# A change to a kernel

A Trainium2 kernel in raw Bass. Each change is traced through the code before it is run; then its result is given, and at the end why.

## The inputs

The reference program's inputs, by name, type and shape:

~~~text
x: float32 [8, 1024, 512]
ctx_1024: float32 [8, 1024, 512]
mask_Bx1x1xS2_bf1: bool [8, 1, 1, 1024]
L0_xattn_Wq: float32 [512, 512]
L0_xattn_Wk: float32 [512, 512]
L0_xattn_Wv: float32 [512, 512]
L0_xattn_Wo: float32 [512, 512]
L0_ffn_W_r: float32 [512, 512]
L0_ffn_W_k: float32 [512, 512]
L0_ffn_W_v: float32 [512, 512]
L0_ffn_mu_r: float32 [512]
L0_ffn_mu_k: float32 [512]
~~~

## The kernel

This version passes the check below. Parts that the changes do not touch are left out, as marked.

~~~python
from contextlib import ExitStack
import concourse.bass as bass
from concourse import mybir
from concourse.alu_op_type import AluOpType as ALU
F32 = mybir.dt.float32
F32R = mybir.dt.float32r
U8 = mybir.dt.uint8
ACT = mybir.ActivationFunctionType
B, L, D = 8, 1024, 512
H, DH = 16, 32
P = 128
C = D // P
BLK = 512
NB = L // BLK
TT = BLK // P
HG = P // DH
G = H // HG
QT = L // P
KC = L // P
NG = B * G
STACK = 3 * DH + 1
EPS = 1e-5
SCALE = float(1.0 / DH ** 0.5)
MASKED = float(2.0 ** 120)
# ... lines 25 to 36 left out
def prepare_weights(nc, tag, weights, halves, ident, identity_made, first, mask=None, mask_rows=None):
    with ExitStack() as ctx:
        nat = [ctx.enter_context(nc.sbuf_tensor(f"{tag}_nat{k}", [P, C, D], F32)) for k in range(len(weights))]
        banks = [ctx.enter_context(nc.psum_tensor(f"{tag}_bank{k}", [P, D], F32)) for k in range(4)]
        loaded = [ctx.enter_context(nc.semaphore(f"{tag}_loaded{k}")) for k in range(len(weights))]
        transposed = ctx.enter_context(nc.semaphore(f"{tag}_transposed"))
        high_made = ctx.enter_context(nc.semaphore(f"{tag}_high"))
        low_made = ctx.enter_context(nc.semaphore(f"{tag}_low"))
        if mask is not None:
            mask_in = ctx.enter_context(nc.sbuf_tensor("mask_in", [B, L], U8))
            mask_row = ctx.enter_context(nc.sbuf_tensor("mask_row", [B, L], F32R))
            mask_loaded = ctx.enter_context(nc.semaphore("mask_loaded"))
            mask_made = ctx.enter_context(nc.semaphore("mask_made"))
            mask_stored = ctx.enter_context(nc.semaphore("mask_stored"))
        block = ctx.enter_context(nc.Block())
        @block.sync
        def _(sp):
            for k, w in enumerate(weights):
                sp.dma_start(nat[k][:], w.rearrange("(o p) c -> p o c", p=P)).then_inc(loaded[k], 16)
            if mask is not None:
                sp.dma_start(mask_in[:], mask.rearrange("b x y k -> (b x y) k")).then_inc(mask_loaded, 16)
                sp.wait_ge(mask_made, 1)
                for g in range(G):
                    sp.dma_start(mask_rows.rearrange("(b g) k -> g b k", g=G)[g],
                                 mask_row[:].bitcast(F32)).then_inc(mask_stored, 16)
                sp.wait_ge(mask_stored, 16 * G)
        @block.gpsimd
        def _(pool):
            if first:
                make_identity(nc, ident, identity_made)
        @block.tensor
        def _(pe):
            pe.wait_ge(identity_made, 2)
            for k in range(len(weights)):
                pe.wait_ge(loaded[k], 16)
                for c in range(C):
                    n = k * C + c
                    if n >= 4:
                        pe.wait_ge(low_made, n - 3)
                    for o in range(C):
                        last = nc.tensor.transpose(banks[n % 4][:, o * P:(o + 1) * P],
                                                   nat[k][:, o, c * P:(c + 1) * P], ident[:])
                    last.then_inc(transposed, 1)
        @block.scalar
        def _(act):
            for k in range(len(weights)):
                for c in range(C):
                    n = k * C + c
                    act.wait_ge(transposed, n + 1)
                    nc.scalar.activation(halves[k][0][:, c, :], banks[n % 4][:], ACT.Copy).then_inc(high_made, 1)
        @block.vector
        def _(dve):
            for k in range(len(weights)):
                for c in range(C):
                    n = k * C + c
                    dve.wait_ge(high_made, n + 1)
                    nc.vector.tensor_tensor(halves[k][1][:, c, :], banks[n % 4][:],
                                            halves[k][0][:, c, :].bitcast(F32), ALU.subtract).then_inc(low_made, 1)
            if mask is not None:
                dve.wait_ge(mask_loaded, 16)
                nc.vector.tensor_scalar(mask_row[:], mask_in[:], MASKED, -MASKED, ALU.mult, ALU.add).then_inc(mask_made, 1)
def project(nc, x, ctx_in, wq, wk, wv, ident, q_half, k_half, v_rows, q_scale=SCALE):
    with ExitStack() as ctx:
        def sb(name, shape, dt=F32):
            return ctx.enter_context(nc.sbuf_tensor("a_" + name, shape, dt))
        def sem(name):
            return ctx.enter_context(nc.semaphore("a_" + name))
# ... lines 104 to 115 left out
        t_bank = [ctx.enter_context(nc.psum_tensor(f"a_t{k}", [P, BLK], F32)) for k in range(2)]
        p_bank = [ctx.enter_context(nc.psum_tensor(f"a_p{k}", [P, BLK], F32)) for k in range(6)]
        x_loaded = [sem(f"x_loaded{j}") for j in range(NB)]
        c_loaded = [sem(f"c_loaded{j}") for j in range(NB)]
        PB = 3 * C
# ... lines 121 to 139 left out
        def _(sp):
            def load_x(i, j):
                sp.dma_start(x_in[j][:], x[i, j * BLK:(j + 1) * BLK, :].rearrange("(t p) c -> p t c", p=P)
                             ).then_inc(x_loaded[j], 16)
            def load_c(i, j):
                sp.dma_start(c_in[j][:], ctx_in[i, j * BLK:(j + 1) * BLK, :].rearrange("(t p) c -> p t c", p=P)
                             ).then_inc(c_loaded[j], 16)
            def store(i, j):
                n = NB * i + j
                for first, out, half, stored in ((0, q_out, q_half, q_stored), (C, k_out, k_half, k_stored)):
                    sp.wait_ge(bank_free, n * PB + (6 + first + C))
                    for s in range(2):
                        sp.dma_start(half[s][i, :, :, j * BLK:(j + 1) * BLK], out[s][:].bitcast(F32)
                                     ).then_inc(stored, 16)
                sp.wait_ge(bank_free, n * PB + (6 + PB))
                for g in range(G):
                    sp.dma_start(v_rows[i, g, :, j * TT:(j + 1) * TT, :], v_out[:, :, g * P:(g + 1) * P]
                                 ).then_inc(v_stored, 16)
            for j in range(NB):
                load_x(0, j)
                load_c(0, j)
            with sp.Fori(0, B - 1) as i:
                for j in range(NB):
                    sp.wait_ge(c_turned, (NB * i + j) * C + C)
                    load_c(i + 1, j)
                    sp.wait_ge(x_turned, (NB * i + j) * C + C)
                    load_x(i + 1, j)
                    store(i, j)
            for j in range(NB):
                store(B - 1, j)
            sp.wait_ge(q_stored, 32 * (NB * B + 1))
            sp.wait_ge(k_stored, 32 * (NB * B + 1))
            sp.wait_ge(v_stored, 16 * G * (NB * B + 1))
        @block.tensor
        def _(pe):
            def turn(src, i, j, before, turned):
                for c in range(C):
                    pe.wait_ge(t_free, (NB * i + j) * 2 * C + (before + c + 1))
                    for tt in range(TT):
                        last = nc.tensor.transpose(t_bank[c % 2][:, tt * P:(tt + 1) * P],
                                                   src[:, tt, c * P:(c + 1) * P], ident[:])
                    last.then_inc(turned, 1)
            def turn_x(i, j):
                pe.wait_ge(normalised, (NB * i + j) + 1)
                turn(x_in[j], i, j, 0, x_turned)
            def turn_c(i, j):
                pe.wait_ge(c_loaded[j], i * 16 + 16)
                turn(c_in[j], i, j, C, c_turned)
            def stage(i, j, ahead):
                n = NB * i + j
                turn_c(i, j)
                for first, w, src in ((0, wq, xT), (C, wk, cT)):
                    pe.wait_ge(t_free, n * 2 * C + (2 + C + first))
                    for o in range(C):
                        pe.wait_ge(bank_free, n * PB + (first + o + 1))
                        products(nc, p_bank[(first + o) % 6][:], lambda s, c: w[s][:, c, o * P:(o + 1) * P],
                                 lambda s, c: src[s][:, c, :]).then_inc(projected, 1)
                if ahead:
                    turn_x(*ahead)
                for tt in range(TT):
                    pe.wait_ge(bank_free, n * PB + (2 * C + tt + 1))
                    products(nc, p_bank[(2 * C + tt) % 6][:], lambda s, c: cT[s][:, c, tt * P:(tt + 1) * P],
                             lambda s, c: wv[s][:, c, :]).then_inc(projected, 1)
            turn_x(0, 0)
            with pe.Fori(0, B - 1) as i:
                stage(i, 0, (i, 1))
                stage(i, 1, (i + 1, 0))
            stage(B - 1, 0, (B - 1, 1))
            stage(B - 1, 1, None)
        @block.gpsimd
        def _(pool):
            nc.gpsimd.memset(power[:], -0.5).then_inc(power_made, 1)
            pool.wait_ge(power_made, 1)
            with pool.Fori(0, NB * B) as n:
                pool.wait_ge(variance_made, n + 1)
                nc.gpsimd.tensor_tensor(rstd[:], variance[:], power[:], ALU.pow).then_inc(rstd_made, 1)
        @block.scalar
        def _(act):
            act.sem_inc(q_stored, 32)
            act.sem_inc(k_stored, 32)
            def split_high(i, j, dst, turned):
                for c in range(C):
                    act.wait_ge(turned, (NB * i + j) * C + (c + 1))
                    nc.scalar.activation(dst[:, c, :], t_bank[c % 2][:], ACT.Copy).then_inc(turned_high, 1)
            def stage(i, j, ahead):
                n = NB * i + j
                split_high(i, j, cT[0], c_turned)
                for out, stored, first, scale in ((q_out, q_stored, 0, SCALE), (k_out, k_stored, C, 1.0)):
                    act.wait_ge(stored, n * 32 + 32)
                    for o in range(C):
                        act.wait_ge(projected, n * PB + (first + o + 1))
                        nc.scalar.activation(out[0][:, o, :], p_bank[(first + o) % 6][:], ACT.Copy, scale=scale
                                             ).then_inc(out_high, 1)
                if ahead:
                    split_high(*ahead, xT[0], x_turned)
            split_high(0, 0, xT[0], x_turned)
            with act.Fori(0, B - 1) as i:
                stage(i, 0, (i, 1))
                stage(i, 1, (i + 1, 0))
            stage(B - 1, 0, (B - 1, 1))
            stage(B - 1, 1, None)
        @block.vector
        def _(dve):
# ... lines 243 to 245 left out
            def moments_of(i, j):
# ... lines 247 to 256 left out
                dve.wait_ge(moments_made, n + 1)
                nc.vector.tensor_scalar(variance[:], moments[:, :, 1], EPS, None, ALU.add).then_inc(variance_made, 1)
            def normalise(i, j):
                dve.wait_ge(rstd_made, (NB * i + j) + 1)
# ... lines 261 to 264 left out
            def split_low(i, j, before, dst):
                for c in range(C):
                    dve.wait_ge(turned_high, (NB * i + j) * 2 * C + (before + c + 1))
                    nc.vector.tensor_tensor(dst[1][:, c, :], t_bank[c % 2][:], dst[0][:, c, :].bitcast(F32),
                                            ALU.subtract).then_inc(t_free, 1)
            def stage(i, j, ahead):
                n = NB * i + j
# ... lines 272 to 296 left out
def attend(nc, q_half, k_half, v_rows, mask_rows, inverse_rows, ident, attended):
    with ExitStack() as ctx:
        def sb(name, shape, dt=F32):
            return ctx.enter_context(nc.sbuf_tensor("b_" + name, shape, dt))
        def sem(name):
            return ctx.enter_context(nc.semaphore("b_" + name))
        U = KC * HG
        HALVES = 2 * HG * QT
        M0, M1, TURN = 3, 28, 28
        SUMS, INVERT, DIVIDE = 4, 12, TURN
        RING = 4
        ADDED = 6
        A = HG * (ADDED - 1)
        W = HG * L // P
        q_stack = [sb(f"q_stack{p}", [STACK + 2, HG, L], F32R) for p in range(2)]
        k_stack = [sb(f"k_stack{p}", [STACK + 2, HG, L], F32R) for p in range(2)]
        v_in = [sb(f"v_in{p}", [P, KC, P]) for p in range(2)]
        prob = [sb(f"prob{k}", [P, HG, L]) for k in range(RING)]
        acc = [sb(f"acc{p}", [P, HG, L]) for p in range(2)]
        neg_max = sb("neg_max", [P, HG * QT, 2])
        neg_row_max = sb("neg_row_max", [P, HG * QT])
        max_half = [sb(f"max_half{s}", [HG * QT, P], F32R) for s in range(2)]
        ones_block = sb("ones_block", [P, DH])
        sums = sb("sums", [P, L])
        sums_in = sb("sums_in", [P, W])
        inverse = sb("inverse", [P, W])
        inverse_wide = sb("inverse_wide", [P, L])
        raw = sb("raw", [P, L])
        result = [sb(f"result{p}", [P, L]) for p in range(2)]
        m_bank = [ctx.enter_context(nc.psum_tensor(f"b_m{k}", [P, BLK], F32)) for k in range(2)]
        score = [ctx.enter_context(nc.psum_tensor(f"b_score{k}", [P, L], F32)) for k in range(2)]
        out_bank = ctx.enter_context(nc.psum_tensor("b_out", [P, L], F32))
        ones_made = sem("ones_made")
        ones_set = sem("ones_set")
        block_made = sem("block_made")
        head_loaded = [[sem(f"head_loaded{p}_{h}") for h in range(HG)] for p in range(2)]
        v_loaded = [sem(f"v_loaded{p}") for p in range(2)]
        m_filled = sem("m_filled")
        m_free = sem("m_free")
        row_max_made = sem("row_max_made")
        max_high = sem("max_high")
        max_set = sem("max_set")
        scored = sem("scored")
        exp_made = sem("exp_made")
        gathered = sem("gathered")
        pool_added = sem("pool_added")
        sums_moved = sem("sums_moved")
        inverse_made = sem("inverse_made")
        inverse_stored = sem("inverse_stored")
        inverse_loaded = sem("inverse_loaded")
# ... lines 347 to 350 left out
        def uses(first, last):
            found = []
            for u in range(U):
                if not last and M0 <= u < M1:
                    found += [(u, "half", n) for n in range(HALVES * (u - M0) // (M1 - M0), HALVES * (u - M0 + 1) // (M1 - M0))]
                if not first and u in (SUMS, SUMS + 1):
                    found.append((u, "sums", u - SUMS))
                if not last and u == TURN:
                    found.append((u, "turn", 0))
            return found
        START = [(0, "half", n) for n in range(HALVES)] + [(0, "turn", 0)]
        FIRST, MIDDLE, LAST, END = uses(True, False), uses(False, False), uses(False, True), [
            (0, "sums", 0), (0, "sums", 1)]
        def used(g, plan):
            if plan is START:
                return 0
            if plan is FIRST:
                return len(START)
            before = len(START) + len(FIRST) - len(MIDDLE)
            return g * len(MIDDLE) + (before + (len(LAST) - len(MIDDLE) if plan is END else 0))
        def slot(p, plan, n):
            g = 2 - p if plan is MIDDLE else NG - 1 if plan is LAST else NG if plan is END else 0
            return (used(g, plan) + n) % 2
        def read(g, plan, kind):
            return used(g, plan) + (2 + max(n for n, use in enumerate(plan) if use[1] == kind) + 1)
        def filled(g, plan, kind):
            return read(g, plan, kind) - 2
        def groups(eng, group):
            group(0, 0, FIRST)
            with eng.Fori(0, NG // 2 - 1) as i:
                group(i * 2 + 1, 1, MIDDLE)
                group(i * 2 + 2, 0, MIDDLE)
            group(NG - 1, 1, LAST)
        LOADS = 7
        @block.sync
        def _(sp):
            def load_head(g, p, h):
                done = head_loaded[p][h]
                for stack, half, order in ((q_stack, q_half, (0, 0, 1)), (k_stack, k_half, (0, 1, 0))):
                    for r, s in enumerate(order):
                        sp.dma_start(stack[p][r * DH:(r + 1) * DH, h, :].bitcast(F32), half[s][g, h * DH:(h + 1) * DH, :]
                                     ).then_inc(done, 16)
                sp.dma_start(k_stack[p][STACK - 1:STACK, h, :].bitcast(F32), mask_rows[g].rearrange("(a k) -> a k", a=1)
                             ).then_inc(done, 16)
            def load_v(g, p):
                sp.dma_start(v_in[p][:], v_rows[g]).then_inc(v_loaded[p], 16)
            def set_maxima(g, p, plan):
                sp.wait_ge(m_free, read(g if plan is START else g - 1, plan, "turn"))
                for s in range(2):
                    sp.dma_start(q_stack[p][STACK + s:STACK + s + 1, :, :].bitcast(F32), max_half[s][:].bitcast(F32)
                                 ).then_inc(max_set, 16)
            def spread_inverse(g, plan):
                sp.wait_ge(m_free, read(g + 1, plan, "sums"))
                for h in range(HG):
                    sp.dma_start(sums_in[h * DH:(h + 1) * DH, :], sums[h * DH:h * DH + 1, :]).then_inc(sums_moved, 16)
                sp.wait_ge(inverse_made, g + 1)
                sp.dma_start(inverse_rows[g].rearrange("h (a w) -> (h a) w", w=W), inverse[:]).then_inc(inverse_stored, 16)
                sp.wait_ge(inverse_stored, g * 16 + 16)
                sp.wait_ge(divided, g + 1)
                for h in range(HG):
                    sp.dma_start(inverse_wide[h * DH:(h + 1) * DH, :],
                                 inverse_rows[g, h:h + 1, :].broadcast_to([DH, L])).then_inc(inverse_loaded, 16)
            def store(g, p):
                sp.wait_ge(divided, g + 2)
                sp.dma_start(attended[g], result[p][:]).then_inc(stored[p], 16)
            def group(g, p, plan):
                if plan is not FIRST:
                    if plan is MIDDLE:
                        sp.wait_ge(scored, g * U)
                        for h in range(HG):
                            load_head(g + 1, 1 - p, h)
                        sp.wait_ge(gathered, g * (2 * KC) + 2 * RING)
                        load_v(g + 1, 1 - p)
                    spread_inverse(g - 1, plan)
                if plan is not LAST:
                    set_maxima(g + 1, 1 - p, plan)
                if plan is not FIRST:
                    store(g - 1, 1 - p)
            sp.wait_ge(ones_made, 1)
            for p in range(2):
                for stack, first, rows in ((q_stack, STACK - 1, 1), (k_stack, STACK, 2)):
                    sp.dma_start(stack[p][first:first + rows, :, :].bitcast(F32),
                                 prob[0][0:rows, :, :]).then_inc(ones_set, 16)
            for p in range(2):
                for h in range(HG):
                    load_head(p, p, h)
                load_v(p, p)
            set_maxima(0, 0, START)
            groups(sp, group)
            spread_inverse(NG - 1, END)
            store(NG - 1, 1)
            for p in range(2):
                sp.wait_ge(stored[p], 16 * (NG // 2 + 1))
        @block.tensor
        def _(pe):
            def unit(g, p, u):
                if u == 0:
                    pe.wait_ge(max_set, g * 32 + 32)
                h, kc = u % HG, u // HG
                for half in range(2):
                    last = nc.tensor.matmul(score[u % 2][:, half * BLK:(half + 1) * BLK], k_stack[p][:, h, kc * P:(kc + 1) * P],
                                            q_stack[p][:, h, half * BLK:(half + 1) * BLK], start=True, stop=True)
                last.then_inc(scored, 1)
            def gather(g, p, kc, half):
                if kc == 0 and half == 0:
                    pe.wait_ge(raw_made, g + 1)
                    pe.wait_ge(v_loaded[p], (g - p) * 8 + 16)
                pe.wait_ge(exp_made, g * U + (kc * HG + HG))
                for h in range(HG):
                    last = nc.tensor.matmul(out_bank[h * DH:(h + 1) * DH, half * BLK:(half + 1) * BLK],
                                            v_in[p][:, kc, h * DH:(h + 1) * DH], prob[kc % RING][:, h, half * BLK:(half + 1) * BLK],
                                            start=kc == 0, stop=kc == KC - 1, tile_position=(0, h * DH))
                last.then_inc(gathered, 1)
            def m_use(g, p, plan, n):
                _, kind, k = plan[n]
                bank = m_bank[slot(p, plan, n)]
                pe.wait_ge(m_free, used(g, plan) + (n + 1))
                if kind == "half":
                    after, q = (g, p) if plan is START else (g + 1, 1 - p), k // 2
                    h, qt = q // QT, q % QT
                    if k % (2 * QT) == 0:
                        pe.wait_ge(head_loaded[after[1]][h], (after[0] - after[1]) * (8 * LOADS) + 16 * LOADS)
                    last = nc.tensor.matmul(bank[:], q_stack[after[1]][0:STACK, h, qt * P:(qt + 1) * P],
                                            k_stack[after[1]][0:STACK, h, k % 2 * BLK:(k % 2 + 1) * BLK], start=True, stop=True)
                elif kind == "turn":
                    pe.wait_ge(row_max_made, g + (1 if plan is START else 2))
                    last = nc.tensor.transpose(bank[0:HG * QT, 0:P], neg_row_max[:], ident[:])
                else:
                    pe.wait_ge(pool_added, (g + 1) * A)
                    parts = [acc[1 - p]] + [prob[kc % RING] for kc in range(ADDED, KC)]
                    for r, part in enumerate(parts):
                        for h in range(HG):
                            last = nc.tensor.matmul(bank[h * DH:(h + 1) * DH, :], ones_block[:], part[:, h, k * BLK:(k + 1) * BLK],
                                                    start=r == 0, stop=r == len(parts) - 1, tile_position=(0, h * DH))
                last.then_inc(m_filled, 1)
            def group(g, p, plan):
                for u in range(U):
                    here = [n for n, use in enumerate(plan) if use[0] == u]
                    for n in here[:1]:
                        m_use(g, p, plan, n)
                    if u + 2 < U:
                        pe.wait_ge(exp_made, g * U + (u + 1))
                        unit(g, p, u + 2)
                    elif plan is not LAST:
                        pe.wait_ge(exp_made, g * U + (u + 1))
                        unit(g + 1, 1 - p, u + 2 - U)
                    for n in here[1:]:
                        m_use(g, p, plan, n)
                    if u % 4 in (1, 3):
                        if u > 4:
                            gather(g, p, u // 4 - 1, u % 4 // 2)
                        elif plan is not FIRST:
                            gather(g - 1, 1 - p, KC - 1, u % 4 // 2)
            pe.sem_inc(gathered, 2 * RING)
            pe.wait_ge(block_made, 1)
            pe.wait_ge(ones_set, 64)
            for n in range(len(START)):
                m_use(0, 0, START, n)
            unit(0, 0, 0)
            unit(0, 0, 1)
            groups(pe, group)
            gather(NG - 1, 1, KC - 1, 0)
            gather(NG - 1, 1, KC - 1, 1)
# ... lines 514 to 516 left out
        def _(pool):
            nc.gpsimd.memset(prob[0][0:2, :, :], 1.0).then_inc(ones_made, 1)
            nc.gpsimd.memset(ones_block[:], 1.0).then_inc(block_made, 1)
            pool.sem_inc(pool_added, A)
            def group(g, p, plan):
                if plan is not FIRST:
                    pool.wait_ge(m_filled, filled(g - 1, MIDDLE, "sums"))
                for kc in range(1, ADDED):
                    for h in range(HG):
                        pool.wait_ge(exp_made, g * U + (kc * HG + h + 1))
                        if kc > 1:
                            pool.wait_ge(pool_added, (g + 1) * A + (HG * (kc - 2) + h + 1))
                        nc.gpsimd.tensor_tensor(acc[p][:, h, :], prob[0][:, h, :] if kc == 1 else acc[p][:, h, :],
                                                prob[kc % RING][:, h, :], ALU.add).then_inc(pool_added, 1)
            groups(pool, group)
        @block.scalar
        def _(act):
            act.sem_inc(raw_made, 1)
            act.wait_ge(ones_set, 64)
            def maxima_high(g, p, plan):
                act.wait_ge(m_filled, read(g if plan is START else g - 1, plan, "turn") - 2)
                if plan is not START:
                    act.wait_ge(max_set, g * 32)
                nc.scalar.activation(max_half[0][:], m_bank[slot(p, plan, len(plan) - 1)][0:HG * QT, 0:P], ACT.Copy
                                     ).then_inc(max_high, 1)
            def group(g, p, plan):
                for u in range(U):
                    h, kc = u % HG, u // HG
                    act.wait_ge(scored, g * U + (u + 1))
                    if h == 0:
                        act.wait_ge(gathered, g * (2 * KC) + (2 * kc + 2))
                    if kc >= RING:
                        act.wait_ge(pool_added, (g + 1) * A + (HG * (max(kc - RING, 1) - 1) + h + 1))
                    elif kc + KC - RING < ADDED:
                        act.wait_ge(pool_added, g * A + (HG * (kc + KC - RING - 1) + h + 1))
                    elif plan is not FIRST and h == 0:
                        act.wait_ge(m_filled, filled(g, plan, "sums"))
                    nc.scalar.activation(prob[kc % RING][:, h, :], score[u % 2][:], ACT.Exp).then_inc(exp_made, 1)
                    if plan is not FIRST and u == 5:
                        act.wait_ge(divided, g)
                        act.wait_ge(gathered, g * (2 * KC) + 2 * RING)
                        nc.scalar.activation(raw[:], out_bank[:], ACT.Copy).then_inc(raw_made, 1)
                    if plan is not LAST and u == TURN + 1:
                        maxima_high(g + 1, p, plan)
            maxima_high(0, 0, START)
            groups(act, group)
            act.wait_ge(divided, NG)
            act.wait_ge(gathered, NG * (2 * KC) + 2 * RING)
            nc.scalar.activation(raw[:], out_bank[:], ACT.Copy).then_inc(raw_made, 1)
        @block.vector
        def _(dve):
            dve.sem_inc(m_free, 2)
            dve.sem_inc(divided, 1)
            dve.sem_inc(sums_moved, 16)
            for p in range(2):
                dve.sem_inc(stored[p], 16)
            def m_use(g, p, plan, n):
                _, kind, k = plan[n]
                bank = m_bank[slot(p, plan, n)]
                dve.wait_ge(m_filled, used(g, plan) + (n + 1))
                if kind == "half":
                    nc.vector.tensor_reduce(neg_max[:, k // 2, k % 2:k % 2 + 1], bank[:], mybir.AxisListType.X, ALU.max,
                                            negate=True).then_inc(m_free, 1)
                    if k == HALVES - 1:
                        dve.wait_ge(m_free, used(g, plan) + (2 + n + 1))
                        nc.vector.tensor_tensor(neg_row_max[:], neg_max[:, :, 0], neg_max[:, :, 1], ALU.min
                                                ).then_inc(row_max_made, 1)
                elif kind == "turn":
                    dve.wait_ge(max_high, g + (1 if plan is START else 2))
                    nc.vector.tensor_tensor(max_half[1][:], bank[0:HG * QT, 0:P], max_half[0][:].bitcast(F32), ALU.subtract
                                            ).then_inc(m_free, 1)
                else:
                    if k == 0:
                        dve.wait_ge(sums_moved, (g - 1) * 64 + 16)
                    nc.vector.tensor_copy(sums[:, k * BLK:(k + 1) * BLK], bank[:]).then_inc(m_free, 1)
            def invert(g):
                dve.wait_ge(sums_moved, g * 64 + 64 + 16)
                nc.vector.reciprocal(inverse[:], sums_in[:]).then_inc(inverse_made, 1)
            def divide(g, p):
                dve.wait_ge(stored[p], (g - p) * 8 + 16)
                dve.wait_ge(raw_made, g + 2)
                dve.wait_ge(inverse_loaded, g * 64 + 64)
                nc.vector.tensor_tensor(result[p][:], raw[:], inverse_wide[:], ALU.mult).then_inc(divided, 1)
            def group(g, p, plan):
                for u in range(U):
                    for n, use in enumerate(plan):
                        if use[0] == u:
                            m_use(g, p, plan, n)
                    if plan is not FIRST and u == INVERT:
                        invert(g - 1)
                    if plan is not FIRST and u == DIVIDE:
                        divide(g - 1, 1 - p)
            for n in range(len(START)):
                m_use(0, 0, START, n)
            groups(dve, group)
            for n in range(len(END)):
                m_use(NG, 0, END, n)
            invert(NG - 1)
            divide(NG - 1, 1)
def finish(nc, x, attended, mu, wo, wr, wk, wv, ident, out):
    with ExitStack() as ctx:
        def sb(name, shape, dt=F32):
            return ctx.enter_context(nc.sbuf_tensor("c_" + name, shape, dt))
        def sem(name):
            return ctx.enter_context(nc.semaphore("c_" + name))
# ... lines 622 to 626 left out
        part = [sb(f"part{c}", [P, BLK]) for c in range(3)]
# ... lines 628 to 641 left out
        t_bank = [ctx.enter_context(nc.psum_tensor(f"c_t{k}", [P, BLK], F32)) for k in range(2)]
        a_bank = [ctx.enter_context(nc.psum_tensor(f"c_a{k}", [P, BLK], F32)) for k in range(2)]
        v_bank = [ctx.enter_context(nc.psum_tensor(f"c_v{k}", [P, BLK], F32)) for k in range(4)]
# ... lines 645 to 681 left out
        def _(sp):
            def load_a(i, j):
                sp.dma_start(a_in[:], attended[i, :, :, j * BLK:(j + 1) * BLK].rearrange("g p t -> p g t")
                             ).then_inc(a_loaded, 16)
            def load_x(i, j):
                sp.dma_start(x1[j][:], x[i, j * BLK:(j + 1) * BLK, :].rearrange("(t p) c -> p t c", p=P)
                             ).then_inc(x_loaded[j], 16)
            def stage(i, j, after):
                n = NB * i + j
                if after:
                    sp.wait_ge(a_high, n + 2)
                    sp.wait_ge(a_low, n + 2)
                    load_a(*after)
                sp.wait_ge(final_made, n * TT + 2 * TT)
                sp.dma_start(out[i, j * BLK:(j + 1) * BLK, :].rearrange("(t p) c -> p t c", p=P), final[:]
                             ).then_inc(stored, 16)
                if after:
                    load_x(*after)
            for k in range(2):
                sp.dma_start(mus[k][:], mu[k].rearrange("(c p) -> p c", p=P), allow_slow_non_contiguous=True).then_inc(mu_loaded, 16)
            load_a(0, 0)
            load_x(0, 0)
            load_x(0, 1)
            sp.wait_ge(a_high, 1)
            sp.wait_ge(a_low, 1)
            load_a(0, 1)
            with sp.Fori(0, B - 1) as i:
                stage(i, 0, (i + 1, 0))
                stage(i, 1, (i + 1, 1))
            stage(B - 1, 0, None)
            stage(B - 1, 1, None)
            sp.wait_ge(stored, 16 * (NB * B + 1))
        @block.gpsimd
        def _(pool):
            nc.gpsimd.memset(power[:], -0.5).then_inc(power_made, 1)
            pool.wait_ge(power_made, 1)
            with pool.Fori(0, NB * B) as n:
                pool.wait_ge(a_high, n + 1)
                nc.gpsimd.tensor_tensor(a_half[1][:], a_in[:], a_half[0][:].bitcast(F32), ALU.subtract).then_inc(a_low, 1)
                pool.wait_ge(variance_made, n + 1)
                nc.gpsimd.tensor_tensor(rstd[:], variance[:], power[:], ALU.pow).then_inc(rstd_made, 1)
        @block.tensor
        def _(pe):
            def attention_out(n, before):
                pe.wait_ge(a_low, n + 1)
                for tt in range(TT):
                    pe.wait_ge(v_free, n * (2 * TT) + (before + tt + 1))
                    products(nc, v_bank[tt][:], lambda s, c: a_half[s][:, c, tt * P:(tt + 1) * P],
                             lambda s, c: wo[s][:, c, :]).then_inc(o_done, 1)
            def turn(n):
                pe.wait_ge(normalised, n + 1)
                for c in range(C):
                    pe.wait_ge(t_free, n * C + (c + 1))
                    for tt in range(TT):
                        last = nc.tensor.transpose(t_bank[c % 2][:, tt * P:(tt + 1) * P], xn[:, tt, c * P:(c + 1) * P], ident[:])
                    last.then_inc(turned, 1)
            def stage(n, ahead):
                pe.wait_ge(mix_low, n * (2 * C) + C)
                for o in range(C):
                    pe.wait_ge(a_free, n * (C + TT) + (o + 1))
                    products(nc, a_bank[o % 2][:], lambda s, c: wk[s][:, c, o * P:(o + 1) * P],
                             lambda s, c: xk[s][:, c, :]).then_inc(k_done, 1)
                if ahead:
                    attention_out(n + 1, -TT)
                pe.wait_ge(mix_low, n * (2 * C) + 2 * C)
                for tt in range(TT):
                    pe.wait_ge(a_free, n * (C + TT) + (C + tt + 1))
                    products(nc, a_bank[tt % 2][:], lambda s, c: xr[s][:, c, tt * P:(tt + 1) * P],
                             lambda s, c: wr[s][:, c, :]).then_inc(r_done, 1)
                if ahead:
                    turn(n + 1)
                pe.wait_ge(kact_low, n * C + 2 * C)
                for tt in range(TT):
                    pe.wait_ge(v_free, n * (2 * TT) + ((2 if ahead else 1) * TT + tt + 1))
                    products(nc, v_bank[tt][:], lambda s, c: kact[s][:, c, tt * P:(tt + 1) * P],
                             lambda s, c: wv[s][:, c, :]).then_inc(v_done, 1)
            attention_out(0, 0)
            turn(0)
            with pe.Fori(0, NB * B - 1) as n:
                stage(n, True)
            stage(NB * B - 1, False)
        @block.scalar
        def _(act):
            def a_split(n, first=False):
                act.wait_ge(a_loaded, n * 16 + 16)
                if not first:
                    act.wait_ge(o_done, n * TT)
                nc.scalar.activation(a_half[0][:], a_in[:], ACT.Copy).then_inc(a_high, 1)
            def turned_copy(n):
                act.wait_ge(carried, n + 1)
                for c in range(C):
                    act.wait_ge(turned, n * C + (c + 1))
                    nc.scalar.activation(xT[:, c, 1:1 + BLK], t_bank[c % 2][:], ACT.Copy).then_inc(t_free, 1)
            def mix_split(n, k):
                for c in range(C):
                    act.wait_ge(mix_made, n * (2 * C) + (k * C + c + 1))
                    nc.scalar.activation((xk, xr)[k][0][:, c, :], mixed[c][:], ACT.Copy).then_inc(mix_high, 1)
            def square_high(n, o):
                act.wait_ge(square_made, n * C + (o + 1))
                nc.scalar.activation(kact[0][:, o, :], act_sq[o][:], ACT.Copy).then_inc(kact_high, 1)
            def stage(n, ahead):
                if ahead:
                    a_split(n + 1)
                for o in range(C):
                    act.wait_ge(k_done, n * C + (o + 1))
                    act.wait_ge(kact_low, n * C + (o + 1))
                    nc.scalar.activation(act_sq[o][:], a_bank[o % 2][:], ACT.Relu).then_inc(a_free, 1)
                    if o:
                        square_high(n, o - 1)
                square_high(n, C - 1)
                act.wait_ge(final_made, n * TT + TT)
                for tt in range(TT):
                    act.wait_ge(r_done, n * TT + (tt + 1))
                    nc.scalar.activation(gate[:, tt, :], a_bank[tt % 2][:], ACT.Sigmoid).then_inc(a_free, 1)
                if ahead:
                    turned_copy(n + 1)
                    mix_split(n + 1, 0)
                    mix_split(n + 1, 1)
            a_split(0, first=True)
            turned_copy(0)
            mix_split(0, 0)
            mix_split(0, 1)
            with act.Fori(0, NB * B - 1) as n:
                stage(n, True)
            stage(NB * B - 1, False)
# ... lines 807 to 849 left out
                def whole(c):
                    dve.wait_ge(part_made, m + (c + 1))
                    nc.vector.scalar_tensor_tensor(mixed[c][:], xT[:, c, 1:1 + BLK], mus[1 - k][:, c:c + 1], part[c % 3][:],
                                                   ALU.mult, ALU.add).then_inc(mix_made, 1)
# ... lines 854 to 872 left out
                def square(o):
                    dve.wait_ge(a_free, n * (C + TT) + (2 + o + 1))
                    nc.vector.tensor_tensor(act_sq[o][:], act_sq[o][:], act_sq[o][:], ALU.mult).then_inc(square_made, 1)
# ... lines 876 to 907 left out
def block_program(nc, x, context, mask, wq, wk, wv, wo, wr, wkf, wvf, mu_r, mu_k, out):
    q_half = [nc.dram_tensor(f"q_half{s}", (B, G, P, L), F32) for s in range(2)]
    k_half = [nc.dram_tensor(f"k_half{s}", (B, G, P, L), F32) for s in range(2)]
    v_rows = nc.dram_tensor("v_rows", (B, G, P, KC, P), F32)
    mask_rows = nc.dram_tensor("mask_rows", (NG, L), F32)
    inverse_rows = nc.dram_tensor("inverse_rows", (NG, HG, L), F32)
    attended = nc.dram_tensor("attended", (NG, P, L), F32)
    with ExitStack() as ctx:
        ident = ctx.enter_context(nc.sbuf_tensor("ident", [P, P], F32))
        identity_made = ctx.enter_context(nc.semaphore("identity_made"))
        with ExitStack() as scope:
            w = [[scope.enter_context(nc.sbuf_tensor(f"qkv_w{k}_{s}", [P, C, D], F32R)) for s in range(2)] for k in range(3)]
# ... lines 920 to 927 left out
        with ExitStack() as scope:
            w = [[scope.enter_context(nc.sbuf_tensor(f"ork_w{k}_{s}", [P, C, D], F32R)) for s in range(2)] for k in range(4)]
# ... lines 930 to 932 left out
_INS = ['x', 'ctx_1024', 'mask_Bx1x1xS2_bf1', 'L0_xattn_Wq', 'L0_xattn_Wk', 'L0_xattn_Wv', 'L0_xattn_Wo',
        'L0_ffn_W_r', 'L0_ffn_W_k', 'L0_ffn_W_v', 'L0_ffn_mu_r', 'L0_ffn_mu_k']
def kernel(**inputs):
# ... lines 936 to 941 left out
    for name in _INS:
        a = _np.ascontiguousarray(inputs[name])
        arrays[f"in_{name}_dram"] = a
        args.append(nc.dram_tensor(f"in_{name}_dram", a.shape, _mybir.dt.from_np(a.dtype), kind="ExternalInput").ap())
    args.append(nc.dram_tensor("out_0_dram", (8, 1024, 512), _mybir.dt.float32, kind="ExternalOutput").ap())
# ... lines 947 to 950 left out
~~~

## The check

Each version is built for the chip and then run in the instruction-level simulator with its race detector on. The run must end, and the outputs must be finite and agree with the reference within bounds. A version can fail by a data race, a semaphore race, a deadlock, NaN or inf, wrong values, a read of memory that it has not written, or a refusal by the build. The simulator fills memory that was never written with NaN and refuses most reads of bytes that still belong to an earlier tile. The race detector takes semaphore waits and drains, with what follows from them, as order. Queue order serves between TensorE's matmuls and transposes, except in the row-tile case below; on another engine it does not order a compute instruction's write after an earlier compute instruction's read, whatever the distance. It also counts as data races, when nothing orders them, two engines on one PSUM bank and 32-partition quadrant, reads included; two matmuls from different row tiles of one tiling mode into one bank and quadrant; and two Pool instructions in which different Q7 cores both read or both write the same 16 partitions, the cores being counted from each operand's start partition. A wait on an engine's compute instruction covers its earlier compute instructions. Most reads of SBUF or PSUM bytes last written under another tensor's name are refused, padding included.

## Change 1, to the kernel above

~~~diff
--- before.py
+++ after.py
@@ -301,8 +301,8 @@
         def sem(name):
             return ctx.enter_context(nc.semaphore("b_" + name))
         U = KC * HG
-        HALVES = 2 * HG * QT
-        M0, M1, TURN = 3, 28, 28
+        TILES = HG * QT
+        M0, M1, TURN = 3, 27, 27
         SUMS, INVERT, DIVIDE = 4, 12, TURN
         RING = 4
         ADDED = 6
@@ -313,9 +313,8 @@
         v_in = [sb(f"v_in{p}", [P, KC, P]) for p in range(2)]
         prob = [sb(f"prob{k}", [P, HG, L]) for k in range(RING)]
         acc = [sb(f"acc{p}", [P, HG, L]) for p in range(2)]
-        neg_max = sb("neg_max", [P, HG * QT, 2])
-        neg_row_max = sb("neg_row_max", [P, HG * QT])
-        max_half = [sb(f"max_half{s}", [HG * QT, P], F32R) for s in range(2)]
+        neg_max = sb("neg_max", [P, TILES])
+        max_half = [sb(f"max_half{s}", [TILES, P], F32R) for s in range(2)]
         ones_block = sb("ones_block", [P, DH])
         sums = sb("sums", [P, L])
         sums_in = sb("sums_in", [P, W])
@@ -323,8 +322,8 @@
         inverse_wide = sb("inverse_wide", [P, L])
         raw = sb("raw", [P, L])
         result = [sb(f"result{p}", [P, L]) for p in range(2)]
-        m_bank = [ctx.enter_context(nc.psum_tensor(f"b_m{k}", [P, BLK], F32)) for k in range(2)]
-        score = [ctx.enter_context(nc.psum_tensor(f"b_score{k}", [P, L], F32)) for k in range(2)]
+        m_bank = [ctx.enter_context(nc.psum_tensor(f"b_m{k}", [P, L], F32)) for k in range(2)]
+        score = [ctx.enter_context(nc.psum_tensor(f"b_score{k}", [P, BLK], F32)) for k in range(2)]
         out_bank = ctx.enter_context(nc.psum_tensor("b_out", [P, L], F32))
         ones_made = sem("ones_made")
         ones_set = sem("ones_set")
@@ -333,13 +332,13 @@
         v_loaded = [sem(f"v_loaded{p}") for p in range(2)]
         m_filled = sem("m_filled")
         m_free = sem("m_free")
-        row_max_made = sem("row_max_made")
         max_high = sem("max_high")
         max_set = sem("max_set")
         scored = sem("scored")
         exp_made = sem("exp_made")
         gathered = sem("gathered")
         pool_added = sem("pool_added")
+        last_added = sem("last_added")
         sums_moved = sem("sums_moved")
         inverse_made = sem("inverse_made")
         inverse_stored = sem("inverse_stored")
@@ -352,13 +351,13 @@
             found = []
             for u in range(U):
                 if not last and M0 <= u < M1:
-                    found += [(u, "half", n) for n in range(HALVES * (u - M0) // (M1 - M0), HALVES * (u - M0 + 1) // (M1 - M0))]
+                    found += [(u, "tile", n) for n in range(TILES * (u - M0) // (M1 - M0), TILES * (u - M0 + 1) // (M1 - M0))]
                 if not first and u in (SUMS, SUMS + 1):
                     found.append((u, "sums", u - SUMS))
                 if not last and u == TURN:
                     found.append((u, "turn", 0))
             return found
-        START = [(0, "half", n) for n in range(HALVES)] + [(0, "turn", 0)]
+        START = [(0, "tile", n) for n in range(TILES)] + [(0, "turn", 0)]
         FIRST, MIDDLE, LAST, END = uses(True, False), uses(False, False), uses(False, True), [
             (0, "sums", 0), (0, "sums", 1)]
         def used(g, plan):
@@ -416,7 +415,7 @@
             def group(g, p, plan):
                 if plan is not FIRST:
                     if plan is MIDDLE:
-                        sp.wait_ge(scored, g * U)
+                        sp.wait_ge(scored, g * (2 * U))
                         for h in range(HG):
                             load_head(g + 1, 1 - p, h)
                         sp.wait_ge(gathered, g * (2 * KC) + 2 * RING)
@@ -443,19 +442,17 @@
                 sp.wait_ge(stored[p], 16 * (NG // 2 + 1))
         @block.tensor
         def _(pe):
-            def unit(g, p, u):
-                if u == 0:
+            def unit(g, p, u, half):
+                if u == 0 and half == 0:
                     pe.wait_ge(max_set, g * 32 + 32)
                 h, kc = u % HG, u // HG
-                for half in range(2):
-                    last = nc.tensor.matmul(score[u % 2][:, half * BLK:(half + 1) * BLK], k_stack[p][:, h, kc * P:(kc + 1) * P],
-                                            q_stack[p][:, h, half * BLK:(half + 1) * BLK], start=True, stop=True)
-                last.then_inc(scored, 1)
+                nc.tensor.matmul(score[half][:], k_stack[p][:, h, kc * P:(kc + 1) * P],
+                                 q_stack[p][:, h, half * BLK:(half + 1) * BLK], start=True, stop=True).then_inc(scored, 1)
             def gather(g, p, kc, half):
                 if kc == 0 and half == 0:
                     pe.wait_ge(raw_made, g + 1)
                     pe.wait_ge(v_loaded[p], (g - p) * 8 + 16)
-                pe.wait_ge(exp_made, g * U + (kc * HG + HG))
+                pe.wait_ge(exp_made, g * (2 * U) + (2 * (kc * HG + HG) + half - 1))
                 for h in range(HG):
                     last = nc.tensor.matmul(out_bank[h * DH:(h + 1) * DH, half * BLK:(half + 1) * BLK],
                                             v_in[p][:, kc, h * DH:(h + 1) * DH], prob[kc % RING][:, h, half * BLK:(half + 1) * BLK],
@@ -465,37 +462,38 @@
                 _, kind, k = plan[n]
                 bank = m_bank[slot(p, plan, n)]
                 pe.wait_ge(m_free, used(g, plan) + (n + 1))
-                if kind == "half":
-                    after, q = (g, p) if plan is START else (g + 1, 1 - p), k // 2
-                    h, qt = q // QT, q % QT
-                    if k % (2 * QT) == 0:
+                if kind == "tile":
+                    after = (g, p) if plan is START else (g + 1, 1 - p)
+                    h, qt = k // QT, k % QT
+                    if qt == 0:
                         pe.wait_ge(head_loaded[after[1]][h], (after[0] - after[1]) * (8 * LOADS) + 16 * LOADS)
-                    last = nc.tensor.matmul(bank[:], q_stack[after[1]][0:STACK, h, qt * P:(qt + 1) * P],
-                                            k_stack[after[1]][0:STACK, h, k % 2 * BLK:(k % 2 + 1) * BLK], start=True, stop=True)
+                    for half in range(2):
+                        last = nc.tensor.matmul(bank[:, half * BLK:(half + 1) * BLK],
+                                                q_stack[after[1]][0:STACK, h, qt * P:(qt + 1) * P],
+                                                k_stack[after[1]][0:STACK, h, half * BLK:(half + 1) * BLK], start=True, stop=True)
                 elif kind == "turn":
-                    pe.wait_ge(row_max_made, g + (1 if plan is START else 2))
-                    last = nc.tensor.transpose(bank[0:HG * QT, 0:P], neg_row_max[:], ident[:])
+                    pe.wait_ge(m_free, used(g, plan) + (n + 2))
+                    last = nc.tensor.transpose(bank[0:TILES, 0:P], neg_max[:], ident[:])
                 else:
+                    pe.wait_ge(last_added, g * HG)
                     pe.wait_ge(pool_added, (g + 1) * A)
-                    parts = [acc[1 - p]] + [prob[kc % RING] for kc in range(ADDED, KC)]
-                    for r, part in enumerate(parts):
+                    for r, part in enumerate((prob[ADDED % RING], acc[1 - p])):
                         for h in range(HG):
-                            last = nc.tensor.matmul(bank[h * DH:(h + 1) * DH, :], ones_block[:], part[:, h, k * BLK:(k + 1) * BLK],
-                                                    start=r == 0, stop=r == len(parts) - 1, tile_position=(0, h * DH))
+                            last = nc.tensor.matmul(bank[h * DH:(h + 1) * DH, 0:BLK], ones_block[:], part[:, h, k * BLK:(k + 1) * BLK],
+                                                    start=r == 0, stop=r == 1, tile_position=(0, h * DH))
                 last.then_inc(m_filled, 1)
             def group(g, p, plan):
                 for u in range(U):
                     here = [n for n, use in enumerate(plan) if use[0] == u]
-                    for n in here[:1]:
-                        m_use(g, p, plan, n)
-                    if u + 2 < U:
-                        pe.wait_ge(exp_made, g * U + (u + 1))
-                        unit(g, p, u + 2)
-                    elif plan is not LAST:
-                        pe.wait_ge(exp_made, g * U + (u + 1))
-                        unit(g + 1, 1 - p, u + 2 - U)
-                    for n in here[1:]:
-                        m_use(g, p, plan, n)
+                    cut = (len(here) + 1) // 2
+                    for half in range(2):
+                        pe.wait_ge(exp_made, g * (2 * U) + (2 * u + half + 1))
+                        if u + 1 < U:
+                            unit(g, p, u + 1, half)
+                        elif plan is not LAST:
+                            unit(g + 1, 1 - p, 0, half)
+                        for n in (here[cut:] if half else here[:cut]):
+                            m_use(g, p, plan, n)
                     if u % 4 in (1, 3):
                         if u > 4:
                             gather(g, p, u // 4 - 1, u % 4 // 2)
@@ -506,8 +504,8 @@
             pe.wait_ge(ones_set, 64)
             for n in range(len(START)):
                 m_use(0, 0, START, n)
-            unit(0, 0, 0)
-            unit(0, 0, 1)
+            unit(0, 0, 0, 0)
+            unit(0, 0, 0, 1)
             groups(pe, group)
             gather(NG - 1, 1, KC - 1, 0)
             gather(NG - 1, 1, KC - 1, 1)
@@ -523,7 +521,7 @@
                     pool.wait_ge(m_filled, filled(g - 1, MIDDLE, "sums"))
                 for kc in range(1, ADDED):
                     for h in range(HG):
-                        pool.wait_ge(exp_made, g * U + (kc * HG + h + 1))
+                        pool.wait_ge(exp_made, g * (2 * U) + 2 * (kc * HG + h + 1))
                         if kc > 1:
                             pool.wait_ge(pool_added, (g + 1) * A + (HG * (kc - 2) + h + 1))
                         nc.gpsimd.tensor_tensor(acc[p][:, h, :], prob[0][:, h, :] if kc == 1 else acc[p][:, h, :],
@@ -537,12 +535,11 @@
                 act.wait_ge(m_filled, read(g if plan is START else g - 1, plan, "turn") - 2)
                 if plan is not START:
                     act.wait_ge(max_set, g * 32)
-                nc.scalar.activation(max_half[0][:], m_bank[slot(p, plan, len(plan) - 1)][0:HG * QT, 0:P], ACT.Copy
+                nc.scalar.activation(max_half[0][:], m_bank[slot(p, plan, len(plan) - 1)][0:TILES, 0:P], ACT.Copy
                                      ).then_inc(max_high, 1)
             def group(g, p, plan):
                 for u in range(U):
                     h, kc = u % HG, u // HG
-                    act.wait_ge(scored, g * U + (u + 1))
                     if h == 0:
                         act.wait_ge(gathered, g * (2 * KC) + (2 * kc + 2))
                     if kc >= RING:
@@ -551,7 +548,10 @@
                         act.wait_ge(pool_added, g * A + (HG * (kc + KC - RING - 1) + h + 1))
                     elif plan is not FIRST and h == 0:
                         act.wait_ge(m_filled, filled(g, plan, "sums"))
-                    nc.scalar.activation(prob[kc % RING][:, h, :], score[u % 2][:], ACT.Exp).then_inc(exp_made, 1)
+                    for half in range(2):
+                        act.wait_ge(scored, g * (2 * U) + (2 * u + half + 1))
+                        nc.scalar.activation(prob[kc % RING][:, h, half * BLK:(half + 1) * BLK], score[half][:], ACT.Exp
+                                             ).then_inc(exp_made, 1)
                     if plan is not FIRST and u == 5:
                         act.wait_ge(divided, g)
                         act.wait_ge(gathered, g * (2 * KC) + 2 * RING)
@@ -574,21 +574,23 @@
                 _, kind, k = plan[n]
                 bank = m_bank[slot(p, plan, n)]
                 dve.wait_ge(m_filled, used(g, plan) + (n + 1))
-                if kind == "half":
-                    nc.vector.tensor_reduce(neg_max[:, k // 2, k % 2:k % 2 + 1], bank[:], mybir.AxisListType.X, ALU.max,
-                                            negate=True).then_inc(m_free, 1)
-                    if k == HALVES - 1:
-                        dve.wait_ge(m_free, used(g, plan) + (2 + n + 1))
-                        nc.vector.tensor_tensor(neg_row_max[:], neg_max[:, :, 0], neg_max[:, :, 1], ALU.min
-                                                ).then_inc(row_max_made, 1)
+                if kind == "tile":
+                    nc.vector.tensor_reduce(neg_max[:, k:k + 1], bank[:], mybir.AxisListType.X, ALU.max, negate=True
+                                            ).then_inc(m_free, 1)
                 elif kind == "turn":
                     dve.wait_ge(max_high, g + (1 if plan is START else 2))
-                    nc.vector.tensor_tensor(max_half[1][:], bank[0:HG * QT, 0:P], max_half[0][:].bitcast(F32), ALU.subtract
+                    nc.vector.tensor_tensor(max_half[1][:], bank[0:TILES, 0:P], max_half[0][:].bitcast(F32), ALU.subtract
                                             ).then_inc(m_free, 1)
                 else:
                     if k == 0:
                         dve.wait_ge(sums_moved, (g - 1) * 64 + 16)
-                    nc.vector.tensor_copy(sums[:, k * BLK:(k + 1) * BLK], bank[:]).then_inc(m_free, 1)
+                    nc.vector.tensor_copy(sums[:, k * BLK:(k + 1) * BLK], bank[:, 0:BLK]).then_inc(m_free, 1)
+            def add_last(g):
+                dve.wait_ge(gathered, g * (2 * KC) + (2 * RING + 2 * (ADDED + 1)))
+                for h in range(HG):
+                    dve.wait_ge(exp_made, g * (2 * U) + 2 * ((KC - 1) * HG + h + 1))
+                    nc.vector.tensor_tensor(prob[ADDED % RING][:, h, :], prob[ADDED % RING][:, h, :], prob[(KC - 1) % RING][:, h, :],
+                                            ALU.add).then_inc(last_added, 1)
             def invert(g):
                 dve.wait_ge(sums_moved, g * 64 + 64 + 16)
                 nc.vector.reciprocal(inverse[:], sums_in[:]).then_inc(inverse_made, 1)
@@ -598,6 +600,8 @@
                 dve.wait_ge(inverse_loaded, g * 64 + 64)
                 nc.vector.tensor_tensor(result[p][:], raw[:], inverse_wide[:], ALU.mult).then_inc(divided, 1)
             def group(g, p, plan):
+                if plan is not FIRST:
+                    add_last(g - 1)
                 for u in range(U):
                     for n, use in enumerate(plan):
                         if use[0] == u:
@@ -609,6 +613,7 @@
             for n in range(len(START)):
                 m_use(0, 0, START, n)
             groups(dve, group)
+            add_last(NG - 1)
             for n in range(len(END)):
                 m_use(NG, 0, END, n)
             invert(NG - 1)
~~~

### Trace

1. The hunks in order.
- Constants: `TILES = 32` replaces `HALVES = 64`; M1 and TURN go from 28 to 27, and DIVIDE follows TURN.
- SBUF: `neg_max` becomes [P,32] and `neg_row_max` goes.
- PSUM: `m_bank` becomes 2 x [P,1024], `score` 2 x [P,512].
- Semaphores: `row_max_made` goes, `last_added` comes.
- `uses`/`START`: 32 "tile" entries instead of 64 halves.
- SP: the `scored` wait is scaled to 2U.
- PE: `unit` takes one half, `scored` counts halves, gather's `exp_made` threshold changes, tile uses fill two banks, turn waits on `m_free`, and sums reads `prob[2]` and `acc`.
- PE group: the order of units and uses within u changes.
- Pool: the `exp_made` wait is scaled.
- ACT: two half exps per unit.
- DVE: one reduce over 1024 columns per tile; the new `add_last` adds `prob[3]` into `prob[2]` in place.

2. PSUM space. `m_bank` takes 2 x 4 KiB, `score` 2 x 2 KiB, `out_bank` 4 KiB: 16 KiB, exactly 8 banks. Each matmul still writes 512 fp32, one bank. The reduce reads 1024 fp32 over two banks; the Trainium skill's advanced-details page says one instruction may read several PSUM banks. SBUF shrinks.

3. Bank bookkeeping. START has 33 entries, FIRST 33, MIDDLE 32+2+1 = 35, LAST 2. `used(g, MIDDLE)` = 31+35g: g=1 gives 66 = 33+33. LAST at g=31 gives 1116 = 66+30*35. END gives 31+35*32-33 = 1118 = 1116+2. Does `slot` keep its parity with g replaced by 2-p? MIDDLE's length is odd, so parity follows g's parity, and p=1 goes with odd g. It holds.

4. Order of uses. At u=4 the plan has tile 1 then sums 0; at u=5, tiles 2, 3, then sums 1. PE issues `here[:cut]` in half 0 and `here[cut:]` in half 1, preserving the order that DVE walks. Use n waits `m_free >= used+n+1`; with the initial 2, uses through n-2 are freed, so the earlier user of the same bank pair is finished.

5. Turn. Can the transpose read `neg_max` before the last reduce lands? `pe.wait_ge(m_free, used(g, plan) + (n + 2))`: in START n=32, value 34 = 2+32, all reduces done. In MIDDLE n=34, every earlier use is freed. That replaces `row_max_made`. The next reduce overwriting `neg_max` waits for a later `m_filled`, which covers the turn on PE. ACT's read of the bank precedes DVE's through `max_high`, so the two engines do not overlap there.

6. Score pipeline. `scored` and `exp_made` both number (g,u,half) as 64g+2u+half+1. Initially units (0,half) give 2. PE at u=0, half 0 waits exp 1, then writes `score[0]` for u=1; half 1 waits exp 2 and writes `score[1]`. At u=31 it waits 64g+63 and 64g+64 and writes group g+1's unit 0. ACT waits the matching `scored` before each read. No bank is shared at once.

7. Gather. For kc=0, half 0 the wait is 64g+7, which is u=3, half 0; half 1 waits 64g+8. Each reads only its own half of all four heads, so the bytes are complete. Pool waits 2*(kc*4+h+1), both halves of that head. SP's `scored >= 64g` means all units of group g-1 are complete before the other stack is reloaded.

8. `add_last(g)` writes `prob[2]`, which holds kc=6. Has gather finished reading it? The wait is 16g+8+14; the start offset is 8 and kc 0..6 contribute 14, so yes. Are the operands written? `exp_made >= 64g+2*(28+h+1)` covers both halves of kc=7, head h, and ACT's earlier kc=6 exps. Pool's older read of `prob[2]` at kc=2 is ordered: ACT's kc=6 exp waits `pool_added` at 4+h+1 within that group, before the exp DVE waits for. Gather kc=7 and DVE both only read `prob[3]`.

9. Sums. PE in group g waits `last_added >= g*4`, the count after `add_last(g-1)`, and `(g+1)*A` for acc: the initial 20 plus g groups of 20. Pool covers kc 0..5, DVE kc 6 and 7, so each block is counted once. The start flag is on `prob[2]`, stop on acc, four column quadrants each, only in 0:512 of the pair; DVE copies `bank[:, 0:BLK]`, all of it written.

10. Reuse of `prob[2]` and `prob[3]` by ACT in group g. For kc=2 and kc=3, h=0 it waits `filled(g, plan, "sums")`, the second sums use, which follows PE's wait on `last_added`; DVE's write and both its reads are thus ordered. Gather readers are covered: kc=2 waits 16g+6 = 8+16(g-1)+14, kc=3 waits 16g+8. Heads 1..3 come after in ACT's stream.

11. Does `add_last` at the head of DVE's group form a cycle? It needs PE's u=31 gather of g-1 and ACT's u=31 exps. PE's u=31 first needs `max_set` for group g, from SP after DVE's turn use at u=27, already behind DVE. DVE's divide at 27 needs `inverse_loaded` from SP, which precedes `set_maxima`, and `raw_made` from ACT's u=5. None waits on `add_last`. PE's u=4 sums then needs `last_added`; ACT needs sums only at u=8, while PE reaches u=5 on exps through u=5.

12. PE's tiles at u=3 need `head_loaded`, issued after `scored >= 64g`, met at u=30 of the previous group, and ahead of SP's `gathered` wait. The turn at u=27 lets ACT reach u=28: unit (28,half) is issued after exp (27,half), and `maxima_high` then sees the turn filled. No cycle appears.

13. Last trip. `add_last(31)` waits gathered 518 and exp up to 2048, both reached in LAST; END sums would need `last_added` 128 = 32*4. The PE lines issuing END are left out; `m_use(NG,0,...)` on DVE implies acc[1], group 31's buffer.

14. Legality. The DVE add has two fp32 SBUF inputs from partition 0, which avoids the skill's quadrant hang. The reduce output [P,1] is in SBUF. No printed line still uses a removed name.

15. Weighing. No fault was found. The riskiest new access is the in-place write of `prob[2]`, closed by `dve.wait_ge(gathered, g * (2 * KC) + (2 * RING + 2 * (ADDED + 1)))` on one side and `pe.wait_ge(last_added, g * HG)` on the other. The forecast is a pass.

Verdict before the run: it passes the check (chance of passing: 90 in 100).

### Result

The version passed the check.

## Why change 1 passed

A near version deadlocked:

~~~text
DeadlockException: Deadlock detected!
simulate(): machine quiescent with 10 timeline(s) still parked — deadlock:
  Core 0: PE waits for DVE, DVE waits for PE.
  The program has branches, so an instruction said to be still to come may never run.
  Core 0: PE is stuck at I-3118 (Matmult, kernel.py:476): b_m_free (Sem145) is 101 and must be >= 102. DVE I-5651 (TensorReduce, kernel.py:577) adds 1 on each pass of its loop, and DVE is stuck in that loop at I-5790; 73 more instructions would add to it.
[cut]
~~~

From that version to this one:

~~~diff
--- before.py
+++ after.py
@@ -486,4 +486,5 @@
                 for u in range(U):
                     here = [n for n, use in enumerate(plan) if use[0] == u]
+                    cut = (len(here) + 1) // 2
                     for half in range(2):
                         pe.wait_ge(exp_made, g * (2 * U) + (2 * u + half + 1))
@@ -492,5 +493,5 @@
                         elif plan is not LAST:
                             unit(g + 1, 1 - p, 0, half)
-                        for n in here[half:half + 1]:
+                        for n in (here[cut:] if half else here[:cut]):
                             m_use(g, p, plan, n)
                     if u % 4 in (1, 3):
~~~

The place most easily broken is u = 5 of a MIDDLE plan. 32 tiles over u = 3 to 26 give tiles 2 and 3 there, and `sums` 1 makes a third use. DVE's `m_use` loop takes every use of u, so PE must issue all three. `(here[cut:] if half else here[:cut])` partitions `here` with `cut = (len(here) + 1) // 2` = 2: tiles 2 and 3 go in half 0, `sums` 1 in half 1, in DVE's order.

The near version's `here[half:half + 1]` issues at most one use per half, so it drops `sums` 1. Because `m_filled` only counts, the next tile's fill stands in for it. The shortfall shows at the turn of the first MIDDLE group, g = 1: START and FIRST give 33 + 33 = 66 uses, and 33 of the 34 before the turn are filled, so `m_filled` stops at 99 and `m_free` at 2 + 99 = 101. The turn (n = 34) waits for 66 + 36 = 102. These are the message's 101 and 102. DVE likely waits for `m_filled` 100 at its last tile, n = 33.

The deciding rule comes from the code: both engines must walk the same list of uses, since their waits are counts. The message confirms it. Until the turn, DVE would take later fills for earlier uses (not run to a value).

On a chip. No chip run of this version is shown, and a pass in the simulator leaves that open.

The trace in hindsight. Step 4 decided it: it listed three uses at u = 5 and noted that the two slices keep them all in DVE's order. Step 3's 66 and step 5's `used + 36` for the turn are the figures behind the near version's 102. Step 13 rests in part on left-out lines, the PE issue of END, and says so; the pass shows that those lines serve in this run. Step 15 ranked the in-place write of `prob[2]` as riskiest, and its two waits do close that access. The near version's fault lay in the slicing of step 4 instead. The pass agrees with step 11's finding of no cycle through `add_last`.

To carry over. When one engine's list of uses is split into slots while another engine walks the whole list against counting semaphores, find the slot with the most entries and check that the slices cover all of them, in order.
